# A change to a kernel

A Trainium2 kernel in Tile. Each change is traced through the code before it is run; then its result is given, and at the end why.

## The kernel

This version passes the check below. Parts that the changes do not touch are left out, as marked.

~~~python
from contextlib import ExitStack
import concourse.bass as bass
import concourse.tile as tile
from concourse import mybir
from concourse.masks import make_identity
from concourse._compat import with_exitstack
FP = mybir.dt.float32
BF = mybir.dt.bfloat16
I32 = mybir.dt.int32
AF = mybir.ActivationFunctionType
ALU = mybir.AluOpType
AX = mybir.AxisListType
PSUM = bass.MemoryType.PSUM
P = 128
LN_EPS = 1e-5
ATT_EPS = 1e-7
RMS_EPS = 1e-5
NEG = -1.0e30
LOW = -3.0e38
ET = mybir.EngineType
BIAS = {"PE": 0.0, "DVE": 0.3, "ACT": 0.0, "POOL": 0.0, "SP": 0.0}
class Val:
    def __init__(self, kind, tile=None):
        self.kind, self.t = kind, tile
        self.users, self.end, self.slot = 0, 0.0, None
        self.parts = {}
class Op:
    def __init__(self, engs, fn, vals, pri, late, size, table):
        self.engs, self.fn, self.vals, self.pri, self.late = engs, fn, vals, pri, late
        self.size, self.table = size, table
        self.preds, self.succs, self.waits = set(), [], 0
        self.ready, self.fin, self.eng = 0.0, 0.0, None
class Plan:
    HOP = 0.2
    LULL, PART, FILL = 0.6, 0.7, 0.22
    def __init__(self, slots, pairs):
        self.free = {k: [[0.0, t] for t in ts] for k, ts in slots.items()}
        self.pairs = [[0.0, 0.0, t] for t in pairs]
        self.ops = []
        self.table = "ln"
        self.sent = 0
        self.log, self.fills = [], []
    def op(self, engs, fn, r=(), w=(), pri=0.0, late=None, after=(), hold=(), size=0.0,
           table=None):
        vals = list(hold)
        for v in hold:
            v.users += 1
        o = Op(dict(engs), fn, vals, pri, late, size, table)
        o.preds.update(after)
        for how, items in ((0, r), (1, w)):
            for it in items:
                v, part = it if isinstance(it, tuple) else (it, None)
                if v not in vals:
                    vals.append(v)
                    v.users += 1
                hit = v.parts if part is None else [p for p in (part, None) if p in v.parts]
                for p in hit:
                    o.preds.update(v.parts[p][0])
                    if how:
                        o.preds.update(v.parts[p][1])
        for how, items in ((0, r), (1, w)):
            for it in items:
                v, part = it if isinstance(it, tuple) else (it, None)
                if how:
                    if part is None:
                        v.parts = {}
                    v.parts[part] = ([o], [])
                else:
                    if part is None and v.parts:
                        for p in v.parts:
                            v.parts[p][1].append(o)
                    else:
                        v.parts.setdefault(part, ([], []))[1].append(o)
        o.preds.discard(o)
        self.ops.append(o)
        return o
# ... lines 77 to 90 left out
    def pick(self, v, t):
        got = self.room(v)
        return min((max(a, t), sib, a, i, h) for a, sib, i, h in got)
    def take(self, v, t):
        at, _, _, i, h = self.pick(v, t)
        if v.kind == "b1":
            v.t = self.pairs[i][2][:, h, :]
            self.pairs[i][h] = None
        elif v.kind == "b2":
            v.t = self.pairs[i][2]
            self.pairs[i][0] = self.pairs[i][1] = None
        else:
            v.t = self.free[v.kind][i][1]
            self.free[v.kind][i][0] = None
        v.slot = (i, h)
    def give(self, v):
        i, h = v.slot
        if v.kind == "b1":
            self.pairs[i][h] = v.end
        elif v.kind == "b2":
            self.pairs[i][0] = self.pairs[i][1] = v.end
        else:
            self.free[v.kind][i][0] = v.end
    def run(self):
# ... lines 115 to 122 left out
        while left:
# ... lines 124 to 141 left out
            o.fn({"PE": self.nc.tensor, "DVE": self.nc.vector, "ACT": self.nc.scalar,
                  "POOL": self.nc.gpsimd, "SP": self.nc.sync}[e])
# ... lines 144 to 146 left out
            left -= 1
            for v in o.vals:
                v.users -= 1
                v.end = max(v.end, o.fin)
# ... lines 151 to 160 left out
    def lull(self, t0, t1):
        n = int(((t1 - t0) * self.PART - 0.1) / self.FILL)
        free = [(p[h], i, h) for i, p in enumerate(self.pairs) for h in range(2)
                if p[h] is not None and p[h] <= t0 + 0.1]
        if t1 - t0 < self.LULL or n < 1 or t0 < 2.5 or not free:
            return
        _, i, h = min(free)
        for _ in range(n):
            self.nc.tensor.matmul(self.pairs[i][2][:, h, 0 : self.idle.shape[1]], self.idle, self.idle,
                                  start=True, stop=True)
        self.pairs[i][h] = t0 + n * self.FILL
        self.fills.append((t0, t1, n))
    def choose(self, ready, clock, keep):
        now = min(clock.values())
        kept = set()
        cand = {e: [] for e in clock}
        for o in ready:
            at = o.ready
            need = [v for v in o.vals if v.kind and v.slot is None]
            ok = True
            if need:
# ... lines 182 to 196 left out
                for v in need:
                    at = max(at, self.pick(v, at)[0])
            e = min(o.engs, key=lambda e: max(clock[e], at) + o.engs[e] + BIAS[e])
            cand[e].append((max(clock[e], at), o))
        best = None
        for e, cs in cand.items():
            if not cs:
                continue
            first = min(s for s, _ in cs)
            for s, o in cs:
                if s <= first + 0.15:
# ... lines 208 to 212 left out
def block_pass(
# ... lines 214 to 216 left out
    over,
    x: bass.AP,
    W: bass.AP,
    Wi: bass.AP,
    Wf: bass.AP,
    Wg: bass.AP,
    conv_i: bass.AP,
    conv_f: bass.AP,
    g_norm: bass.AP,
    Wo: bass.AP,
    gate_w: bass.AP,
    expert_bias: bass.AP,
    w1: bass.AP,
    w2: bass.AP,
    w3: bass.AP,
    out: bass.AP,
):
    nc = tc.nc
    B, T, C = x.shape
    NB = T // P
    NH = W.shape[0] - 3 * C
    HS = C // NH
    HV = HS + 1
    NG = NH // 4
    NE, _, HID = w1.shape
    CK = conv_i.shape[1]
    PAD = CK - 1
    FCH = [(f, min(P, HID - f)) for f in range(0, HID, P)]
    NF_ = len(FCH)
    HD = NF_ * P
    assert C == P
    HT = B // 2 * NB
    ALL = (2 * HT * P + NE * (P - 1)) // P
    NS = min(most, ALL)
    tagn = "all" if over is None else ""
    GR = 4
    RW = C + 1
    NROW = 2 * HT * P
    FIRST, PER = 12, 1
    assert T == 4 * P and C == P and HS == 8 and NH == 16
    const = ctx.enter_context(tc.tile_pool(name="const", bufs=1))
    psum = ctx.enter_context(tc.tile_pool(name="psum", bufs=1, space=PSUM))
    def tile_of(shape, nm, dt=FP):
        return const.tile(shape, dt, tag=nm, name=nm)
    def many(nm, n, shape, dt=FP):
        return [tile_of(shape, f"{nm}{k}", dt) for k in range(n)]
    banks = psum.tile([P, 8, T], FP, tag="ps", name="ps")
    pairs_ps = [banks[:, 2 * k : 2 * k + 2, :] for k in range(4)]
    vt = many("v", 2, [P, NB, NH // 2, 3, HV])
    ot = many("vo", 2, [P, 6, NH // 2, 3, HV])
    gst = [tile_of([P, 2, 4, T], f"gst{k}", BF) for k in range(2)]
    padt = many("pd", 4, [P, PAD + T])
    xkt = many("xk", 4, [P, NB, RW])
    wst = many("ws", 6, [P, HID + HD])
    plan = Plan(
        {
            "k2": many("k2_", 16, [P, T]),
            "k4": many("k4_", 6, [P, 2 * T]),
            "dec": many("dec", 3, [P, 2 * T]),
            "v": vt, "vo": ot, "gs": gst, "pad": padt,
            "ws": wst,
            "ab": many("ab", 3, [P, P]),
            "lq": many("lq", 2, [P, 2, NB * NH]),
            "rest": many("rest", 2, [P, NB * NH]),
            "G3": many("G3_", 2, [P, 3, NB * NH], BF),
            "GT": many("GT_", 2, [NB * NH, 3, P], BF),
            "st": many("st", 6, [P, NB, 10]),
            "yb": many("yb", 3, [P, 2, NB * 4 * 2 * HV]),
            "xb": many("xb", 4, [P, GR, RW]),
            "y": many("y", 10, [P, C]),
            **{f"xk{k}": xkt[k : k + 1] for k in range(4)},
            "sm": many("sm", 28, [P, (NB + 1) * NE]),
            "big": many("big", 1, [P, NS * NE]),
            "of": many("of", 2, [P, NS], I32),
            "sl": many("slt", 4, [P, 2 * NB], I32),
            "h2": many("h2_", 6, [P, 2, NB * NE]),
            "hot": many("hot", 2, [P, NB + 1, NE], BF),
        },
        pairs_ps,
    )
    plan.nc = nc
    op = plan.op
    def fixed(shape, nm, dt=FP):
        return Val(None, tile_of(shape, nm, dt))
    def new(kind):
        return Val(kind)
    def ve(n, ps=False):
        return 0.12 + n * (0.00098 if ps else 0.0009)
    def act(n):
        return 0.215 + n * 0.00071
    def pool(n):
        return 0.3 + n * 0.0019
    def either(n):
        return {"DVE": ve(n, True), "ACT": act(n)}
    def flex(n):
        return {"DVE": ve(n) + 0.1, "POOL": pool(n)}
    def pe(n, passes=2):
        return passes * (0.03 + n * 0.0008)
    def pb(n):
        return 0.03 + n * 0.0006
    def copy(e, dst, src):
        if e is nc.scalar:
            e.copy(dst, src)
        else:
            e.tensor_copy(dst, src)
    def fours(t):
        return t.rearrange("p (n c) -> p n c", n=NB)
    xs = [fixed([P, NB, C], f"x{b}") for b in range(B)]
    wnat = new("k2")
    wT = fixed([P, 4, P], "wT")
    wfk = fixed([P, CK, C], "wfk")
    gnat = fixed([NE, C], "gnat")
    gT = fixed([P, NE], "gT")
    bias8 = fixed([P, NE], "bias8")
    we = fixed([P, NF_, NE, C], "we")
    hw = fixed([P, 4, C], "hw")
    cw = fixed([P, 2, CK], "cw")
    gn = fixed([P, 1], "gn")
    gn2 = fixed([P, 1], "gn2")
    zero = fixed([P, RW], "zero")
    ident, ones, upto, after_, negm = (
        fixed([P, P], nm) for nm in ("ident", "ones", "upto", "after", "negm")
    )
    negm4 = fixed([P, 4, P], "negm4", BF)
    identb, upto_b, ones_b = (fixed([P, P], nm, BF) for nm in ("identb", "upto_b", "ones_b"))
    mhalf, aeps = fixed([P, 1], "mhalf"), fixed([P, 1], "aeps")
    kidx, jidx, eidx = fixed([P, NB], "kidx"), fixed([P, NS], "jidx"), fixed([P, NE], "eidx")
    hsel = fixed([P, NG], "hsel")
    slots_v = [Val(None, t) for t in vt + ot + gst + padt + xkt]
    slots_w = [Val(None, t) for t in wst]
    xg = [Val(None, tc.dram_tile([ALL * P, RW], FP, name=f"xg{tagn}{k}")) for k in range(4)]
    yg = [Val(None, tc.dram_tile([NROW, C], FP, name=f"yg{tagn}{k}")) for k in range(4)]
    plan.idle = ones.t
    def sp(fn, r=(), w=(), pri=0.0, late=2.2, after=(), cost=0.5, size=0.1, q="SP"):
        return op({q: cost}, fn, r, w, pri, late, after, size=size)
    PRE, LATER, INIT = -5000.0, -4000.0, -2500.0
    sp(lambda e: e.dma_start(out=xs[0].t, in_=x[0].rearrange("(n p) c -> p n c", p=P)),
       w=[xs[0]], pri=PRE, size=1.3)
    sp(lambda e: (
        e.dma_start(out=fours(wnat.t)[:, 0:3, :], in_=W[0 : 3 * C, :].rearrange("(k p) c -> p k c", p=P)),
        e.dma_start(out=fours(wnat.t)[:NH, 3, :], in_=W[3 * C : 3 * C + NH, :]),
    ), w=[wnat], pri=PRE + 1, cost=1.0, size=1.0)
    for b in range(1, B):
        sp(lambda e, b=b: e.dma_start(out=xs[b].t, in_=x[b].rearrange("(n p) c -> p n c", p=P)),
           w=[xs[b]], pri=PRE + 2 + b, size=1.3)
    def pl(fn, r=(), w=(), pri=PRE, n=128):
        return op({"POOL": pool(n)}, fn, r, w, pri)
    pl(lambda e: make_identity(nc, ident.t), w=[ident], n=300)
    pl(lambda e: e.affine_select(
        out=upto.t, in_=ones.t, pattern=[[1, P]], compare_op=ALU.is_ge, fill=0.0,
        base=0, channel_multiplier=-1), r=[ones], w=[upto], pri=PRE + 2)
    pl(lambda e: e.affine_select(
        out=after_.t, in_=ones.t, pattern=[[-1, P]], compare_op=ALU.is_gt, fill=0.0,
        base=0, channel_multiplier=1), r=[ones], w=[after_], pri=PRE + 3)
    op({"DVE": 0.2}, lambda e: e.memset(mhalf.t, -0.5), w=[mhalf], pri=PRE - 1)
    op({"DVE": 0.2}, lambda e: e.memset(aeps.t, ATT_EPS), w=[aeps], pri=PRE + 1)
    op({"DVE": ve(P)}, lambda e: e.tensor_scalar(negm.t, upto.t, -NEG, NEG, ALU.mult, ALU.add),
       r=[upto], w=[negm], pri=INIT)
    op({"DVE": ve(T)}, lambda e: e.tensor_copy(
        negm4.t, negm.t.unsqueeze(1).to_broadcast([P, 4, P])), r=[negm], w=[negm4], pri=INIT)
    op({"DVE": ve(P)}, lambda e: e.tensor_copy(identb.t, ident.t), r=[ident], w=[identb], pri=INIT)
    op({"DVE": ve(P)}, lambda e: e.tensor_reduce(
        hsel.t, ident.t.rearrange("p (j g d) -> p g j d", g=NG, d=HS), AX.XY, ALU.add),
       r=[ident], w=[hsel], pri=INIT)
    for k, t in enumerate(padt):
        pl(lambda e, t=t: e.memset(t[:, 0:PAD], 0.0), w=[slots_v[6 + k]], n=32, pri=-600.0)
    for k, t in enumerate(xkt):
        pl(lambda e, t=t, k=k: e.iota(
            t[:, :, C : C + 1].rearrange("p n o -> p (n o)").bitcast(I32), pattern=[[P, NB]],
            base=k % 2 * HT * P + k // 2 * T, channel_multiplier=1), w=[slots_v[10 + k]], n=32, pri=-600.0)
    pl(lambda e: (
        e.memset(zero.t[:, 0:C], 0.0),
        e.iota(zero.t[:, C : C + 1].bitcast(I32), pattern=[[0, 1]], base=NROW,
               channel_multiplier=0),
    ), w=[zero], n=128, pri=LATER + 1)
    for k, t in enumerate(wst):
        pl(lambda e, t=t: e.memset(t[:, 2 * HID :], 0.0), w=[slots_w[k]], n=32, pri=-600.0)
    pl(lambda e: e.memset(ones_b.t, 1.0), w=[ones_b], n=64, pri=-600.0)
    op({"DVE": ve(P)}, lambda e: e.tensor_tensor(upto_b.t, upto.t, ident.t, ALU.subtract),
       r=[upto, ident], w=[upto_b], pri=-600.0)
    pl(lambda e: e.iota(kidx.t, pattern=[[P, NB]], base=0, channel_multiplier=0,
                        allow_small_or_imprecise_dtypes=True), w=[kidx], n=32, pri=-600.0)
    pl(lambda e: e.iota(jidx.t, pattern=[[1, NS]], base=0, channel_multiplier=0,
                        allow_small_or_imprecise_dtypes=True), w=[jidx], n=32, pri=-600.0)
    pl(lambda e: e.iota(eidx.t, pattern=[[1, NE]], base=-NE, channel_multiplier=0,
                        allow_small_or_imprecise_dtypes=True), w=[eidx], n=32, pri=-600.0)
    def initial(mark):
        for k, t in enumerate(vt):
            op({"POOL": 1.2}, lambda e, t=t: (
                e.memset(t, 0.0), e.memset(t[:, :, :, 0::2, HS:HV], 1.0)),
               w=[slots_v[k]], pri=INIT + 20 * k, after=mark)
        for k, t in enumerate(ot):
            op({"POOL": 1.3}, lambda e, t=t: e.memset(t, 0.0), w=[slots_v[2 + k]],
               pri=INIT + 1 + 20 * k, after=mark)
        for k, t in enumerate(gst):
            for u in range(2):
                op({"DVE": 1.76}, lambda e, t=t, u=u: e.memset(t[:, u], 1.0 - 2.0 * u),
                   w=[(slots_v[4 + k], u)], pri=INIT + 2 + u + 20 * k, after=mark)
    warm = new("b1")
    for k in range(14):
        op({"PE": 0.45}, lambda e: e.matmul(
            warm.t[:, 0:P], ones.t, ones.t, start=True, stop=True), r=[ones], w=[warm], pri=INIT)
    pw = new("b1")
    op({"PE": 0.8}, lambda e: [
        e.transpose(fours(pw.t)[:, k, :], fours(wnat.t)[:, k, :], ident.t) for k in range(3)
    ] + [e.transpose(fours(pw.t)[:, 3, :NH], fours(wnat.t)[:NH, 3, :], ident.t[:NH, :NH])],
# ... lines 423 to 426 left out
    def later(mark):
        a = [mark]
        sp(lambda e: (
            e.dma_start(out=gnat.t, in_=gate_w),
            e.dma_start(out=bias8.t, in_=expert_bias.partition_broadcast(P)),
        ), w=[gnat, bias8], pri=LATER, after=a, cost=1.0)
        sp(lambda e: (
            e.dma_start(out=cw.t[:, 0, :], in_=conv_i), e.dma_start(out=cw.t[:, 1, :], in_=conv_f),
            e.dma_start(out=gn.t, in_=g_norm.unsqueeze(1)),
        ), w=[cw, gn], pri=LATER + 1, after=a, cost=1.5)
        for k, w in enumerate((Wi, Wf, Wg, Wo)):
            sp(lambda e, k=k, w=w: e.dma_start(out=hw.t[:, k, :], in_=w), w=[(hw, k)],
               pri=LATER + 2 + k, after=a, size=0.4)
        big = []
        def piece(fn, r, w, size, pri):
            big.append(sp(fn, r=r, w=w, pri=pri, size=size, after=a + big[-1:]))
        def cleared(k):
            n = (NS + 2) // 3
            for c in range(0, NS, n):
                m = min(n, NS - c)
                piece(lambda e, c=c, m=m, k=k: e.dma_start(
                    out=xg[k].t[c * P : (c + m) * P].rearrange("(n p) c -> p n c", p=P),
                    in_=zero.t.unsqueeze(1).to_broadcast([P, m, RW])),
                    [zero], [(xg[k], c)], 2.5, LATER + 10 + k)
        cleared(0)
        for x_ in range(0, NE, 2):
            for k, (f0, fn) in enumerate(FCH):
                piece(lambda e, k=k, f0=f0, fn=fn, x_=x_: e.dma_start(
                    out=we.t[:fn, k, x_ : x_ + 2, :],
                    in_=w2[x_ : x_ + 2, f0 : f0 + fn, :].rearrange("e f c -> f e c")),
                    [], [(we, (k, x_))], 1.0, LATER + 11)
        for k in range(1, 4):
            cleared(k)
        pw2 = new("b1")
        op({"PE": 0.2}, lambda e: e.transpose(pw2.t[:, 0:NE], gnat.t, ident.t[:NE, :NE]),
           r=[gnat, ident], w=[pw2], pri=LATER)
        op({"DVE": 0.2}, lambda e: e.tensor_copy(gT.t, pw2.t[:, 0:NE]), r=[pw2], w=[gT], pri=LATER)
        op({"DVE": 0.2}, lambda e: e.tensor_scalar(gn2.t, gn.t, -0.5, None, ALU.mult),
           r=[gn], w=[gn2], pri=LATER)
        dg = new("k2")
        op({"POOL": pool(T)}, lambda e: e.tensor_tensor(
            dg.t.rearrange("p (k c) -> p k c", k=CK),
            ident.t.unsqueeze(1).to_broadcast([P, CK, C]),
            cw.t[:, 1, :].unsqueeze(2).to_broadcast([P, CK, C]), ALU.mult),
           r=[ident, cw], w=[dg], pri=-600.0)
        pc = new("b1")
        op({"PE": pe(T)}, lambda e: e.matmul(pc.t, ones.t, dg.t, start=True, stop=True),
           r=[ones, dg], w=[pc], pri=-600.0)
        op({"DVE": ve(T, True)}, lambda e: e.tensor_tensor(
            wfk.t, pc.t.rearrange("p (k c) -> p k c", k=CK),
            hw.t[:, 1, :].unsqueeze(1).to_broadcast([P, CK, C]), ALU.mult),
           r=[pc, hw], w=[wfk], pri=-600.0)
    def normed(b, dst, part, pri, start=()):
        st = new("st")
        xb = xs[b]
        for n in range(NB):
            op({"DVE": 0.21}, lambda e, n=n: e.bn_stats(st.t[:, n, 0:6], xb.t[:, n, :]),
               r=[xb], w=[(st, n)], pri=pri, after=start)
        op({"DVE": 0.3}, lambda e: [e.bn_aggr(st.t[:, n, 6:8], st.t[:, n, 0:6]) for n in range(NB)],
           r=[st], w=[st], pri=pri)
# ... lines 487 to 490 left out
        op({"DVE": 0.2}, lambda e: e.scalar_tensor_tensor(
            st.t[:, :, 8], st.t[:, :, 6], -1.0, st.t[:, :, 9], ALU.mult, ALU.mult), r=[st], w=[(st, "b")], pri=pri)
        last = None
        for n in range(NB):
            to = lambda n=n: dst.t[:, part * T + n * P : part * T + (n + 1) * P]
            last = op({"DVE": 0.32, "ACT": 0.4}, lambda e, n=n, to=to: (
                e.activation(to(), xb.t[:, n, :], AF.Identity, scale=st.t[:, n, 9:10], bias=st.t[:, n, 8:9])
                if e is nc.scalar else
                e.tensor_scalar(to(), xb.t[:, n, :], st.t[:, n, 9:10], st.t[:, n, 8:9], ALU.mult, ALU.add)),
               r=[st, xb], w=[(dst, part * NB + n)], pri=pri)
        return last
    def turned(src, part, dst, at, pri):
        ps = new("b1")
        op({"PE": 0.46}, lambda e: [
            e.transpose(ps.t[:, n * P : (n + 1) * P],
                        src.t[:, part * T + n * P : part * T + (n + 1) * P], ident.t)
            for n in range(NB)
        ], r=[(src, part * NB + n) for n in range(NB)] + [ident], w=[ps], pri=pri, hold=[dst])
        op(either(T), lambda e: copy(e, dst.t[:, at : at + T], ps.t), r=[ps], w=[(dst, part)], pri=pri)
    pairs = [(i, j) for j in range(NB - 1) for i in range(j + 1, NB)]
    NF = NB - 1
# ... lines 512 to 515 left out
    def gates(b, pri):
# ... lines 517 to 524 left out
        qT, kf, lq, v = new("k2"), new("k2"), new("lq"), new("v")
        op({"PE": 2 * pe(T)}, lambda e: [
            e.matmul(pp.t[:, w, :], wT.t[:, w, :], xnT.t, start=True, stop=True) for w in range(2)
        ], r=[wT, xnT], w=[pp], pri=pri, hold=[qT, kf])
        pr = new("b2")
        wg = wT.t.rearrange("p k c -> p (k c)")[:, 2 * P : 3 * P + NH]
        p4 = lambda: pr.t.rearrange("p k (u c) -> p (k u) c", u=2)
        op({"PE": 1.05}, lambda e: [
            e.matmul(p4()[:, n, 0 : P + NH], xnT.t[:, n * P : (n + 1) * P], wg, start=True, stop=True)
            for n in range(NB)
        ], r=[wT, xnT], w=[pr], pri=pri, hold=[lq, v])
        op(either(T), lambda e: copy(e, qT.t, pp.t[:, 0, :]), r=[pp], w=[qT], pri=pri)
        op(either(T), lambda e: copy(e, kf.t, pp.t[:, 1, :]), r=[pp], w=[kf], pri=pri)
# ... lines 538 to 540 left out
        op({"DVE": 0.45}, lambda e: (
            e.tensor_scalar(lo(), r4(), 0.0, None, ALU.min),
            e.scalar_tensor_tensor(ng(), lo(), 2.0, r4(), ALU.mult, ALU.subtract),
        ), r=[pr], w=[lq], pri=pri)
        lns.append(op({"ACT": 0.6}, lambda e: (
            e.activation(lq.t[:, 1, :], lq.t[:, 1, :], AF.Exp),
            e.activation(lq.t[:, 1, :], lq.t[:, 1, :], AF.Ln, bias=ones.t[:, 0:1]),
# ... lines 548 to 555 left out
        pg = new("b1")
        G3, rest, ab = new("G3"), new("rest"), new("ab")
        op({"PE": 0.9}, lambda e: (
            e.matmul(pg.t[:, 0:n0], upto.t, lq.t[:, 0, :], start=True, stop=True),
            e.matmul(pg.t[:, n0 : n0 + n1], after_.t, lq.t[:, 0, 0:n1], start=True, stop=True),
            e.matmul(pg.t[:, n0 + n1 : n0 + n1 + n2], ones.t, lq.t[:, 0, NH : NH + n2],
                     start=True, stop=True),
        ), r=[upto, after_, ones, lq], w=[pg], pri=pri, hold=[G3, rest, ab])
        gv = lambda t: t.rearrange("p (g j n) -> p g j n", g=NG, n=NB)
        ge = lambda: pg.t[:, 0:n0].rearrange("p (n j g) -> p g j n", n=NB, g=NG)
        op({"DVE": 0.85}, lambda e: (
            e.tensor_copy(gv(G3.t[:, 0, :]), ge()),
            e.tensor_tensor(gv(rest.t), ge(), gv(G3.t[:, 0, :]), ALU.subtract),
            e.tensor_copy(G3.t[:, 1, :], rest.t),
            e.tensor_tensor(G3.t[:, 2, :], rest.t, G3.t[:, 1, :], ALU.subtract),
        ), r=[pg], w=[G3, rest], pri=pri)
        op({"ACT": 0.3}, lambda e: e.activation(ab.t, pg.t[:, NH : NH + P], AF.Exp),
           r=[pg], w=[ab], pri=pri)
        p3, GT = new("b1"), new("GT")
        p3v = lambda: p3.t[0 : NB * NH, 0 : 3 * P].rearrange("p (r t) -> p r t", r=3)
        op({"PE": 0.35}, lambda e: [
            e.matmul(p3v()[:, k, :], G3.t[:, k, :], identb.t, start=True, stop=True) for k in range(3)
        ], r=[G3, identb], w=[p3], pri=pri, hold=[GT])
# ... lines 579 to 602 left out
    ROUND = (((0, 0, 4),), ((1, 1, 3), (3, 3, 1)), ((2, 2, 2),))
    AT = {(t, 0): (0, t * P) for t in range(NB)}
# ... lines 605 to 618 left out
            def go(e):
                for k in range(2):
                    e.matmul(pd.t[:, k, :], identb.t, negm4.t, start=True, stop=False)
                for hh in range(4):
                    for k in range(2):
                        r, t = 32 * (2 * half + k), slice(hh * P, (hh + 1) * P)
                        e.matmul(pd.t[:, k, t], gs.t[r : r + 6, 0, g, t], gs.t[r : r + 6, 1, g, t],
                                 start=False, stop=(hh == 3))
# ... lines 627 to 636 left out
            def go(e):
                c = 0
                for s, t0, tn in ROUND[rnd]:
                    for hh in range(4):
                        r = slice(32 * hh, 32 * hh + 32)
                        e.matmul(sps[hh // 2].t[:, hh % 2, c : c + tn * P],
                                 kT.t[r, s * P : (s + 1) * P], qT.t[r, t0 * P : (t0 + tn) * P],
                                 start=True, stop=True)
                    c += tn * P
# ... lines 646 to 764 left out
    def spaced(e):
        if plan.sent:
            e.memset(dummy, 0.0)
        plan.sent = 2
    def seqs(q):
        return list(range(q * B // 2, (q + 1) * B // 2))
    routed = {}
    over_v = Val(None, over and over[0])
    firsts = {}
    def route(gen, q, i, pri):
        nm = f"{gen}_{q}"
        xn, xnT = new("k2"), new("k2")
# ... lines 777 to 784 left out
        def wide(c):
            return c.unsqueeze(2).to_broadcast([P, NB, NE])
        def each(c):
            return c.unsqueeze(1).to_broadcast([P, NB, NE])
        def sm():
            return new("sm")
        def dve(fn, r, w, pri=pri, cost=0.2):
            return op({"DVE": cost}, fn, r, w, pri=pri)
        sc, mx, key, best, tmp, tk, mk, tp = (sm() for _ in range(8))
# ... lines 794 to 809 left out
        for k, h in enumerate((hot1, hot2)):
# ... lines 811 to 816 left out
            dve(lambda e: e.tensor_tensor(g3(tmp.t), g3(tmp.t), each(eidx.t), ALU.mult), [tmp, eidx], [tmp])
            dve(lambda e: e.tensor_reduce(cv(best), g3(tmp.t), AX.X, ALU.min), [tmp], [best])
            dve(lambda e, h=h: e.tensor_tensor(g3(h()), wide(cv(best)), each(eidx.t), ALU.is_equal),
                [best, eidx], [(hots, k)])
        dve(lambda e: (
            e.tensor_tensor(hot.t[:, 0:NB, :], g3(hot1()), g3(hot2()), ALU.add),
            e.memset(hot.t[:, NB, :], 0.0),
        ), [hots], [hot], cost=0.25)
        pp = new("b1")
        def ranks(e):
            hf = hot.t.rearrange("p n e -> p (n e)")
            e.matmul(pp.t[:, 0 : (NB + 1) * NE], upto_b.t, hf, start=True, stop=False)
            for mm in range(NB):
                e.matmul(
                    pp.t[:, (mm + 1) * NE : (NB + 1) * NE].rearrange("p (n e) -> p n e", e=NE), ones_b.t,
                    hot.t[:, mm, :].unsqueeze(1).to_broadcast([P, NB - mm, NE]),
                    start=False, stop=(mm == NB - 1))
        op({"PE": 0.27}, ranks, r=[hot, upto_b, ones_b], w=[pp], pri=pri)
        xk = [new(f"xk{2 * i + k}") for k in range(2)]
        sel = new("h2")
# ... lines 837 to 848 left out
        def blocks(count, r):
            dve(lambda e: e.tensor_tensor(
                c3(), count().unsqueeze(2).to_broadcast([P, NE, NB]),
                kidx.t.unsqueeze(1).to_broadcast([P, NE, NB]), ALU.is_gt), [r, kidx], [cm])
            dve(lambda e: e.tensor_reduce(ce(nb), c3(), AX.X, ALU.add), [cm], [nb])
            dve(lambda e: e.tensor_tensor_scan(
                ce(end), ones.t[:, 0:NE], ce(nb), 0.0, ALU.mult, ALU.add), [ones, nb], [end])
        def owners(last, ex):
            past = new("big")
            p3 = lambda: past.t.rearrange("p (j e) -> p j e", e=NE)
            dve(lambda e: e.tensor_tensor(
                p3(), jidx.t.unsqueeze(2).to_broadcast([P, NS, NE]),
                ce(last).unsqueeze(1).to_broadcast([P, NS, NE]), ALU.is_ge), [jidx, last], [past],
                pri=pri + 2, cost=0.35)
            dve(lambda e: e.tensor_reduce(ex.t[:, 0:NS], p3(), AX.X, ALU.add), [past], [ex],
                pri=pri + 2, cost=0.35)
        if i == 0:
            blocks(tots, pp)
# ... lines 867 to 877 left out
        else:
# ... lines 879 to 889 left out
            dve(lambda e: e.tensor_tensor(g3(place.t), g3(place.t), each(ce(base)), ALU.add), [place, base], [place])
        at, slot = new("h2"), new("sl")
        dve(lambda e: e.tensor_tensor(h4(at), both(place.t), h4(hots), ALU.mult), [place, hots], [at])
        dve(lambda e: e.tensor_reduce(k2(tp), h4(at), AX.X, ALU.add), [at], [tp])
        dve(lambda e: e.tensor_copy(slot.t, tp.t[:, 0 : 2 * NB]), [tp], [slot])
        xgv = xg[2 * (gen - 1) + q]
        offs, puts, ins = routed.setdefault((gen, q), (new("of"), [], []))
        def put(e, n, k):
            spaced(e)
            d = e.indirect_dma_start(
                out=xgv.t, out_offset=bass.IndirectOffsetOnAxis(ap=slot.t[:, k * NB + n : k * NB + n + 1], axis=0),
                in_=xk[k].t[:, n, :], in_offset=None)
            tc.declare_no_dep(d.ins, group=f"put_{tagn}{nm}", reason="no two tokens have the same place")
            tc.add_to_no_dep_group(f"put_{tagn}{nm}", d.ins)
            ins.append(d.ins)
        for n in range(NB):
            for k in range(2):
                puts.append(op({"POOL": 1.25}, lambda e, n=n, k=k: put(e, n, k),
                               r=[xk[k], slot, xgv], late=1.6,
                               pri=CH[q] + 10.0 - 2 * i if gen == 2 else pri + 4 - 3 * i))
        if i == 0:
            return
        tot, ex1 = sm(), sm()
        dve(lambda e: e.tensor_scalar(
            ce(tot), ce(end), end0.t[:, NE - 1 : NE], None, ALU.add), [end, end0], [tot], pri=pri + 2)
        if over is not None:
            dve(lambda e: e.tensor_tensor(over[0], over[0], tot.t[:, NE - 1 : NE], ALU.max),
                [tot, over_v], [over_v], pri=1000.0)
        owners(tot, ex1)
        dve(lambda e: e.scalar_tensor_tensor(
            ex0.t[:, 0:NS], ex0.t[:, 0:NS], float(NE), ex0.t[:, 0:NS], ALU.is_lt, ALU.mult),
            [ex0], [ex0], pri=pri + 2)
        dve(lambda e: e.tensor_tensor(ex1.t[:, 0:NS], ex1.t[:, 0:NS], ex0.t[:, 0:NS], ALU.add),
            [ex0, ex1], [ex1], pri=pri + 2)
        dve(lambda e: e.tensor_scalar(
            offs.t, ex1.t[:, 0:NS], float(NE - 1), float(C), ALU.min, ALU.mult), [ex1], [offs],
            pri=pri + 2, cost=0.25)
    sent = {}
    def turn(gen, q, j):
        n = FIRST + j // PER
        return [done[min(n, B * NG - 1)]] if (gen, q) == (1, 0) else []
    def experts(gen, q, pri):
        nm = f"{gen}_{q}"
        offs, puts, pins = routed[gen, q]
        xgv, ygv = xg[2 * (gen - 1) + q], yg[2 * (gen - 1) + q]
        wf = we.t.rearrange("p k e c -> p (k e c)")
        scat, sins, seconds = [], [], []
        regs, rows = {}, {}
        why = "the expert was limited to the last"
        for u in range((NS + GR - 1) // GR):
            n = min(GR, NS - u * GR)
            xb, xT = new("xb"), new("k2")
            p0 = pri + 3.0 * u
            def load(e, xb=xb, u=u, n=n):
                ld = e.dma_start(
                    out=xb.t[:, 0:n, :],
                    in_=xgv.t[u * GR * P : (u * GR + n) * P, :].rearrange("(n p) c -> p n c", p=P))
                for i in pins:
                    tc.add_manual_dep(
                        ld.ins, i.name,
                        mybir.DependencyInfo(mybir.DependencyClass.Sync, mybir.DependencyReason.DATA),
                        reason="every row is in its place")
            sp(load, r=[xgv], w=[xb], pri=p0 - 4.0, after=puts, size=1.3)
            px = new("b1")
            op({"PE": 0.11 * n}, lambda e, xb=xb, px=px, n=n: [
                e.transpose(px.t[:, k * P : (k + 1) * P], xb.t[:, k, 0:C], ident.t) for k in range(n)
            ], r=[xb, ident], w=[px], pri=p0 - 1.0, hold=[xT])
            op(either(n * P), lambda e, px=px, xT=xT, n=n: copy(e, xT.t[:, 0 : n * P], px.t[:, 0 : n * P]),
               r=[px], w=[xT], pri=p0 - 1.0)
            for k in range(n):
                j = u * GR + k
                pj = pri + 0.75 * j
                if j % 2 == 0:
                    def load_regs(e, j=j):
                        m = min(2, NS - j)
                        _, vals = nc.values_load_multi_w_load_instructions(
                            offs.t[0:1, j : j + m], engines=[ET.PE], min_val=0,
                            max_val=(NE - 1) * C, skip_runtime_bounds_check_because=why)
                        for d in range(m):
                            regs[j + d] = nc.s_assert_within(
                                vals[d], 0, (NE - 1) * C, skip_runtime_bounds_check_because=why)
                    rl = op({"PE": 0.1}, load_regs, r=[offs], pri=pj - 1.5,
                            after=seconds[j - 6 : j - 5] if j >= 6 else [])
                    def load_rows(e, j=j):
                        m = min(2, NS - j)
                        _, vals = nc.values_load_multi_w_load_instructions(
                            offs.t[0:1, j : j + m], engines=[ET.SP], min_val=0,
                            max_val=(NE - 1) * C, skip_runtime_bounds_check_because=why)
                        for d in range(m):
                            rows[j + d] = nc.s_assert_within(
                                vals[d], 0, (NE - 1) * C, skip_runtime_bounds_check_because=why)
                    rw = op({"SP": 0.6}, load_rows, r=[offs], pri=pj - 6.5)
                ws = new("ws")
                sp(lambda e, j=j, ws=ws: [
                    e.dma_start(out=ws.t[:, w * HID : (w + 1) * HID],
                                in_=wn.rearrange("e c f -> (e c) f")[bass.ds(rows[j], P), :])
                    for w, wn in enumerate((w1, w3))
                ], w=[ws], pri=pj - 6.0, after=[rw], size=1.3, cost=0.8)
                early = bool(turn(gen, q, j)) and turn(gen, q, j)[0] is not done[B * NG - 1]
                ph, sl, th, hT, hp, y = (new(t) for t in ("b2", "k2", "k2", "k2", "b1", "y"))
                op({"PE": 1.33}, lambda e, k=k, ph=ph, xT=xT, ws=ws: [
                    e.matmul(ph.t[:, w, kk * P : (kk + 1) * P],
                             ws.t[:, w * HID + kk * P : w * HID + (kk + 1) * P],
                             xT.t[:, k * P : (k + 1) * P], start=True, stop=True)
                    for w in range(2) for kk in range(NF_)
                ], r=[xT, ws] + slots_w, w=[ph], pri=pj, after=turn(gen, q, j), hold=[sl, hT] + [th] * early)
                if early:
                    tanhs.append(op({"ACT": act(HD)}, lambda e, ph=ph, th=th: e.activation(
                        th.t[:, 0:HD], ph.t[:, 0, 0:HD], AF.Tanh, scale=0.5),
                        r=[ph], w=[th], pri=pj, table=("exp", "silu")))
                    op({"DVE": ve(HD, True)}, lambda e, ph=ph, th=th, sl=sl: e.scalar_tensor_tensor(
                        sl.t[:, 0:HD], th.t[:, 0:HD], 1.0, ph.t[:, 0, 0:HD], ALU.add, ALU.mult),
                       r=[th, ph], w=[sl], pri=pj)
                else:
                    silus.append(op({"ACT": act(HD)}, lambda e, ph=ph, sl=sl: e.activation(
                        sl.t[:, 0:HD], ph.t[:, 0, 0:HD], AF.Silu),
                        r=[ph], w=[sl], pri=pj, table=("silu",)))
                op({"DVE": ve(HD, True) + 0.03}, lambda e, ph=ph, sl=sl, hT=hT: e.tensor_tensor(
                    hT.t[:, 0:HD], sl.t[:, 0:HD], ph.t[:, 1, 0:HD], ALU.mult),
                   r=[sl, ph], w=[hT], pri=pj)
                seconds.append(op({"PE": 0.68}, lambda e, j=j, hp=hp, hT=hT: [
                    e.matmul(hp.t[:, 0:C], hT.t[0:fn, kk * P : (kk + 1) * P],
                             wf[0:fn, bass.ds(regs[j] + kk * NE * C, C)],
                             start=(kk == 0), stop=(kk == NF_ - 1)) for kk, (f0, fn) in enumerate(FCH)
                ], r=[hT, we], w=[hp], pri=pj - 0.3, after=[rl], hold=[y]))
                half = 0.5 if early else 1.0
                op({"ACT": 0.27, "DVE": ve(C, True)}, lambda e, hp=hp, y=y, half=half: (
                    e.activation(y.t, hp.t[:, 0:C], AF.Copy, scale=half)
                    if e is nc.scalar else
                    e.tensor_scalar(y.t, hp.t[:, 0:C], half, None, ALU.mult)
                ), r=[hp], w=[y], pri=pj - 0.3)
                def scatter(e, k=k, xb=xb, y=y):
                    spaced(e)
                    d = e.indirect_dma_start(
                        out=ygv.t, out_offset=bass.IndirectOffsetOnAxis(
                            ap=xb.t[:, k, C : C + 1].bitcast(I32), axis=0),
                        in_=y.t, in_offset=None, bounds_check=NROW - 1, oob_is_err=False)
                    tc.declare_no_dep(d.ins, group=f"row_{tagn}{nm}", reason="no two results have the same row")
                    tc.add_to_no_dep_group(f"row_{tagn}{nm}", d.ins)
                    sins.append(d.ins)
                scat.append(op({"POOL": 1.05}, scatter, r=[y, xb], pri=pj - 0.3, late=2.3))
        sent[gen, q] = (scat, sins)
    def combine(gen, q, i, pri, store):
        scat, sins = sent[gen, q]
        ygv, b = yg[2 * (gen - 1) + q], seqs(q)[i]
        for k in range(2):
            yk = new("k2")
            def load(e, k=k, yk=yk):
                r0 = k * HT * P + i * T
                ld = e.dma_start(
                    out=fours(yk.t), in_=ygv.t[r0 : r0 + T, :].rearrange("(n p) c -> p n c", p=P))
                for s in sins:
                    tc.add_manual_dep(
                        ld.ins, s.name,
                        mybir.DependencyInfo(mybir.DependencyClass.Sync, mybir.DependencyReason.DATA),
                        reason="every result is in its row")
            sp(load, r=[ygv], w=[yk], pri=pri, after=scat, size=1.3, q="ACT" if store and k else "SP")
            op(flex(T) if store else {"DVE": ve(T)}, lambda e, yk=yk: e.tensor_tensor(xs[b].t, xs[b].t, fours(yk.t), ALU.add),
               r=[yk, xs[b]], w=[xs[b]], pri=pri)
# ... lines 1049 to 1051 left out
    def hgrn(b, pri):
# ... lines 1053 to 1056 left out
        acc, ft, fg, sg, u, o, o2 = (new("k2") for _ in range(7))
        op({"PE": pe(T)}, lambda e: e.matmul(pi.t, hw.t[:, 0, :], xnT.t[:, PAD:], start=True, stop=True),
           r=[(hw, 0), xnT], w=[pi], pri=pri, hold=[acc])
        op({"PE": CK * pe(T)}, lambda e: [
            e.matmul(pf.t, wfk.t[:, k, :], xnT.t[:, k : k + T], start=(k == 0), stop=(k == CK - 1))
            for k in range(CK)
        ], r=[wfk, xnT] + slots_v[6:10], w=[pf], pri=pri, hold=[ft])
        op({"PE": pe(T)}, lambda e: e.matmul(pg.t, hw.t[:, 2, :], xnT.t[:, PAD:], start=True, stop=True),
           r=[(hw, 2), xnT], w=[pg], pri=pri, hold=[sg])
        op(either(T), lambda e: (
            e.activation(acc.t, pi.t, AF.Copy, scale=cw.t[:, 0, PAD:CK]) if e is nc.scalar else
# ... lines 1068 to 1073 left out
        op({"ACT": act(T)}, lambda e: e.activation(ft.t, pf.t, AF.Tanh, scale=0.5),
           r=[pf], w=[ft], pri=pri, table=("silu", "exp"))
        silus.append(op({"ACT": act(T)}, lambda e: e.activation(u.t, acc.t, AF.Silu),
                        r=[acc], w=[u], pri=pri, table=("silu",)))
        op({"ACT": act(T), "DVE": ve(T)}, lambda e: (
# ... lines 1079 to 1082 left out
        op({"DVE": 1.1}, lambda e: e.tensor_tensor_scan(o.t, fg.t, u.t, 0.0, ALU.mult, ALU.add),
           r=[fg, u], w=[o], pri=pri)
        silus.append(op({"ACT": act(T)}, lambda e: e.activation(sg.t, pg.t, AF.Silu),
                        r=[pg], w=[sg], pri=pri + 1, table=("silu",)))
        op({"ACT": act(T)}, lambda e: e.activation(o2.t, o.t, AF.Square), r=[o], w=[o2], pri=pri)
# ... lines 1088 to 1090 left out
        cols = lambda n: slice(n * P, (n + 1) * P)
        op({"PE": 0.79}, lambda e: [
            e.matmul(pss.t[:, n : n + 1], o2.t[:, cols(n)], ones.t[:, 0:1], start=True, stop=True)
            for n in range(NB)
        ], r=[o2, ones], w=[pss], pri=pri)
        op({"PE": 4 * pe(P)}, lambda e: [
            e.matmul(pq.t[:, cols(n)], sg.t[:, cols(n)], hw.t[:, 3, :], start=True, stop=True)
            for n in range(NB)
# ... lines 1099 to 1111 left out
    with tc.manual_schedule():
# ... lines 1113 to 1120 left out
        CH = (-1000.0, -500.0)
        for b in range(B):
# ... lines 1123 to 1126 left out
            route(1, b // 2, b % 2, CH[b // 2] + 6 - b % 2)
        for gen in (1, 2):
            for q in range(2):
                experts(gen, q, 100.0 * (2 * gen + q))
                for i in range(2):
                    combine(gen, q, i, CH[q] + i, gen == 2)
                    if gen == 1:
                        hgrn(seqs(q)[i], CH[q] + i)
                        route(2, q, i, CH[q] + (1.0 if i == 0 else 5.0))
# ... lines 1136 to 1143 left out
def kernel_body(tc, *aps):
    nc = tc.nc
    with tc.tile_pool(name="over", bufs=1) as pool:
        over = [pool.tile([P, 1], dt, tag=nm, name=nm) for nm, dt in (("over", FP), ("redo", I32))]
        block_pass(tc, 20, over, *aps)
        redo = nc.values_load(over[1][0:1, 0:1], min_val=0, max_val=1,
                              skip_runtime_bounds_check_because="the flag is 0 or 1")
        with tc.If(redo > 0):
            block_pass(tc, 23, None, *aps)
_INS = [
# ... lines 1154 to 1157 left out
_OUTS = [((4, 512, 128), "float32")]
def kernel(**inputs):
# ... lines 1160 to 1166 left out
    for name in _INS:
        a = _np.ascontiguousarray(inputs[name])
        arrays[f"in_{name}_dram"] = a
        args.append(nc.dram_tensor(f"in_{name}_dram", a.shape, _mybir.dt.from_np(a.dtype), kind="ExternalInput").ap())
    for i, (shape, dtype) in enumerate(_OUTS):
        dt = _mybir.dt.from_np(_np.dtype(dtype))
        args.append(nc.dram_tensor(f"out_{i}_dram", shape, dt, kind="ExternalOutput").ap())
# ... lines 1174 to 1179 left out
~~~

## The check

Each version is built for the chip and then run in the instruction-level simulator with its race detector on. The run must end, and the outputs must be finite and agree with the reference within bounds. A version can fail by a data race, a semaphore race, a deadlock, NaN or inf, wrong values, a read of memory that it has not written, or a refusal by the build. The simulator fills memory that was never written with NaN and refuses most reads of bytes that still belong to an earlier tile. Tile gives a tile its slot at its first write; tiles of one tag take their slots in the order in which the code first writes them, while other ready work may be reordered; a deadlock over slots is found when the kernel is built. The race detector takes semaphore waits and drains, with what follows from them, as order. Queue order serves between TensorE's matmuls and transposes, except in the row-tile case below; on another engine it does not order a compute instruction's write after an earlier compute instruction's read, whatever the distance. It also counts as data races, when nothing orders them, two engines on one PSUM bank and 32-partition quadrant, reads included; two matmuls from different row tiles of one tiling mode into one bank and quadrant; and two Pool instructions in which different Q7 cores both read or both write the same 16 partitions, the cores being counted from each operand's start partition. A wait on an engine's compute instruction covers its earlier compute instructions. Most reads of SBUF or PSUM bytes last written under another tensor's name are refused, padding included.

## Change 1, to the kernel above

~~~diff
--- before.py
+++ after.py
@@ -267,7 +267,7 @@
     gst = [tile_of([P, 2, 4, T], f"gst{k}", BF) for k in range(2)]
     padt = many("pd", 4, [P, PAD + T])
     xkt = many("xk", 4, [P, NB, RW])
-    wst = many("ws", 6, [P, HID + HD])
+    wst = many("ws", 5, [P, 2 * HID + HD])
     plan = Plan(
         {
             "k2": many("k2_", 16, [P, T]),
@@ -328,7 +328,7 @@
     gnat = fixed([NE, C], "gnat")
     gT = fixed([P, NE], "gT")
     bias8 = fixed([P, NE], "bias8")
-    we = fixed([P, NF_, NE, C], "we")
+    we = fixed([P, NE, HD], "we")
     hw = fixed([P, 4, C], "hw")
     cw = fixed([P, 2, CK], "cw")
     gn = fixed([P, 1], "gn")
@@ -343,7 +343,6 @@
     kidx, jidx, eidx = fixed([P, NB], "kidx"), fixed([P, NS], "jidx"), fixed([P, NE], "eidx")
     hsel = fixed([P, NG], "hsel")
     slots_v = [Val(None, t) for t in vt + ot + gst + padt + xkt]
-    slots_w = [Val(None, t) for t in wst]
     xg = [Val(None, tc.dram_tile([ALL * P, RW], FP, name=f"xg{tagn}{k}")) for k in range(4)]
     yg = [Val(None, tc.dram_tile([NROW, C], FP, name=f"yg{tagn}{k}")) for k in range(4)]
     plan.idle = ones.t
@@ -389,8 +388,8 @@
         e.iota(zero.t[:, C : C + 1].bitcast(I32), pattern=[[0, 1]], base=NROW,
                channel_multiplier=0),
     ), w=[zero], n=128, pri=LATER + 1)
-    for k, t in enumerate(wst):
-        pl(lambda e, t=t: e.memset(t[:, 2 * HID :], 0.0), w=[slots_w[k]], n=32, pri=-600.0)
+    last = FCH[-1][1]
+    pl(lambda e: e.memset(we.t[last:, :, HD - C :], 0.0), w=[(we, "rest")], n=700, pri=-600.0)
     pl(lambda e: e.memset(ones_b.t, 1.0), w=[ones_b], n=64, pri=-600.0)
     op({"DVE": ve(P)}, lambda e: e.tensor_tensor(upto_b.t, upto.t, ident.t, ALU.subtract),
        r=[upto, ident], w=[upto_b], pri=-600.0)
@@ -452,7 +451,7 @@
         for x_ in range(0, NE, 2):
             for k, (f0, fn) in enumerate(FCH):
                 piece(lambda e, k=k, f0=f0, fn=fn, x_=x_: e.dma_start(
-                    out=we.t[:fn, k, x_ : x_ + 2, :],
+                    out=we.t[:fn, x_ : x_ + 2, k * C : (k + 1) * C],
                     in_=w2[x_ : x_ + 2, f0 : f0 + fn, :].rearrange("e f c -> f e c")),
                     [], [(we, (k, x_))], 1.0, LATER + 11)
         for k in range(1, 4):
@@ -932,9 +931,9 @@
         nm = f"{gen}_{q}"
         offs, puts, pins = routed[gen, q]
         xgv, ygv = xg[2 * (gen - 1) + q], yg[2 * (gen - 1) + q]
-        wf = we.t.rearrange("p k e c -> p (k e c)")
+        wf = we.t.rearrange("p e f -> p (e f)")
         scat, sins, seconds = [], [], []
-        regs, rows = {}, {}
+        rows = {}
         why = "the expert was limited to the last"
         for u in range((NS + GR - 1) // GR):
             n = min(GR, NS - u * GR)
@@ -960,16 +959,6 @@
                 j = u * GR + k
                 pj = pri + 0.75 * j
                 if j % 2 == 0:
-                    def load_regs(e, j=j):
-                        m = min(2, NS - j)
-                        _, vals = nc.values_load_multi_w_load_instructions(
-                            offs.t[0:1, j : j + m], engines=[ET.PE], min_val=0,
-                            max_val=(NE - 1) * C, skip_runtime_bounds_check_because=why)
-                        for d in range(m):
-                            regs[j + d] = nc.s_assert_within(
-                                vals[d], 0, (NE - 1) * C, skip_runtime_bounds_check_because=why)
-                    rl = op({"PE": 0.1}, load_regs, r=[offs], pri=pj - 1.5,
-                            after=seconds[j - 6 : j - 5] if j >= 6 else [])
                     def load_rows(e, j=j):
                         m = min(2, NS - j)
                         _, vals = nc.values_load_multi_w_load_instructions(
@@ -984,7 +973,7 @@
                     e.dma_start(out=ws.t[:, w * HID : (w + 1) * HID],
                                 in_=wn.rearrange("e c f -> (e c) f")[bass.ds(rows[j], P), :])
                     for w, wn in enumerate((w1, w3))
-                ], w=[ws], pri=pj - 6.0, after=[rw], size=1.3, cost=0.8)
+                ] + [e.dma_start(out=ws.t[:, 2 * HID :], in_=wf[:, bass.ds(rows[j] * NF_, HD)])], r=[we], w=[ws], pri=pj - 6.0, after=[rw], size=2.0, cost=1.2)
                 early = bool(turn(gen, q, j)) and turn(gen, q, j)[0] is not done[B * NG - 1]
                 ph, sl, th, hT, hp, y = (new(t) for t in ("b2", "k2", "k2", "k2", "b1", "y"))
                 op({"PE": 1.33}, lambda e, k=k, ph=ph, xT=xT, ws=ws: [
@@ -992,7 +981,7 @@
                              ws.t[:, w * HID + kk * P : w * HID + (kk + 1) * P],
                              xT.t[:, k * P : (k + 1) * P], start=True, stop=True)
                     for w in range(2) for kk in range(NF_)
-                ], r=[xT, ws] + slots_w, w=[ph], pri=pj, after=turn(gen, q, j), hold=[sl, hT] + [th] * early)
+                ], r=[xT, ws], w=[ph], pri=pj, after=turn(gen, q, j), hold=[sl, hT] + [th] * early)
                 if early:
                     tanhs.append(op({"ACT": act(HD)}, lambda e, ph=ph, th=th: e.activation(
                         th.t[:, 0:HD], ph.t[:, 0, 0:HD], AF.Tanh, scale=0.5),
@@ -1007,11 +996,11 @@
                 op({"DVE": ve(HD, True) + 0.03}, lambda e, ph=ph, sl=sl, hT=hT: e.tensor_tensor(
                     hT.t[:, 0:HD], sl.t[:, 0:HD], ph.t[:, 1, 0:HD], ALU.mult),
                    r=[sl, ph], w=[hT], pri=pj)
-                seconds.append(op({"PE": 0.68}, lambda e, j=j, hp=hp, hT=hT: [
+                seconds.append(op({"PE": 0.68}, lambda e, hp=hp, hT=hT, ws=ws: [
                     e.matmul(hp.t[:, 0:C], hT.t[0:fn, kk * P : (kk + 1) * P],
-                             wf[0:fn, bass.ds(regs[j] + kk * NE * C, C)],
+                             ws.t[0:fn, 2 * HID + kk * C : 2 * HID + (kk + 1) * C],
                              start=(kk == 0), stop=(kk == NF_ - 1)) for kk, (f0, fn) in enumerate(FCH)
-                ], r=[hT, we], w=[hp], pri=pj - 0.3, after=[rl], hold=[y]))
+                ], r=[hT, ws], w=[hp], pri=pj - 0.3, hold=[y]))
                 half = 0.5 if early else 1.0
                 op({"ACT": 0.27, "DVE": ve(C, True)}, lambda e, hp=hp, y=y, half=half: (
                     e.activation(y.t, hp.t[:, 0:C], AF.Copy, scale=half)
~~~

### Trace

1. The diff in order.
 - `wst`: 6 tiles of `HID + HD` columns become 5 of `2 * HID + HD`, tag family `ws`.
 - `we`: `[P, NF_, NE, C]` becomes `[P, NE, HD]`.
 - `slots_w` goes, with the six memsets of `t[:, 2 * HID :]`.
 - New Pool memset of `we.t[last:, :, HD - C :]`, part `"rest"`, where `last = FCH[-1][1]`.
 - The w2 loads write `we.t[:fn, x_ : x_ + 2, k * C : (k + 1) * C]`.
 - `wf` flattens `(e f)`; `regs`, `load_regs` and `rl` go.
 - The `ws` load gains a third DMA, SBUF to SBUF, at column `rows[j] * NF_`, with `r=[we]`.
 - The first matmuls drop `slots_w`; the second ones read `ws` instead of `we`.

2. Sizes. `HID` is not printed. The six first matmuls implied by cost 1.33 at about 0.22 each, and three at 0.68, suggest `NF_ = 3`, `HD = 384`. `HID` then lies in 257..384. Three chunks are used below; the layout algebra holds for any `NF_`.

3. Layout of `we`. Expert e, chunk k is now at flat column `e * HD + k * C`. `rows[j]` holds `e * C`, because `offs` is the expert number times `float(C)`. So `rows[j] * NF_ = e * NF_ * C = e * HD`. For e = 0 the slice is 0..383. For e = 3 it starts at 1152. For the last expert it ends at `(NE - 1) * HD + HD = NE * HD`, exactly the row's end. No access leaves the tensor, and later dimensions stay inside a partition.

4. Contents of the copy. Column `2 * HID + kk * C` of `ws` receives chunk kk of the selected expert. The second matmul reads `ws.t[0:fn, 2 * HID + kk * C : ...]` against `hT.t[0:fn, ...]`: both start at partition 0, with equal contraction counts, in SBUF. The product is the old one.

5. Is every byte the copy reads written? It takes all 128 partitions. Chunks 0 and 1 have `fn = 128` and are filled. The last chunk fills partitions 0..last-1, and the memset fills last..127 for all experts in columns `HD - C`..`HD`. Together they cover the tensor. The copy has `r=[we]` without a part, so `hit` takes every part, `"rest"` included, and Tile tracks the accesses. Does the memset collide with the w2 loads? They meet at partition `last` but share none.

6. Do the first matmuls read unwritten bytes now that the zeroing is gone? For w = 1, kk = 2 the columns are `HID + 256`..`HID + 384`. Those from `2 * HID` on used to be the zero tail, and now fall in the w2 copy, since `HID + HD <= 2 * HID + HD`. They are written by a DMA of the same op before the read. For w = 0 the tail falls in w3's columns. The odd finite products land only on output partitions `fn` and up of the last chunk. `hT.t[0:fn, ...]` excludes them, so neither NaN nor a wrong term enters.

7. Waits removed with the blocks. `after=[rl]` protected only the PE register use. `slots_w` ordered the zeroing. The second matmul now has `r=[hT, ws]`, so the plan keeps `ws` until it finishes, and the reload of a slot also gets the tile's access tracking. `seconds` is still appended and now has no printed reader.

8. Could five slots lock? One `ws` lives from its load through the first matmuls to the second. The second needs `hp` in PSUM; `y` is held with it. It takes no new `ws`. With tiles j = 0..4 holding five slots, j = 5 waits for second 0, which depends on `hT`, and that on first 0. No edge returns to load 5. `sl` and `hT` are taken at the first matmul as before. The loads also wait for `we`; its pieces depend on `zero` and earlier pieces, not on experts. `room`, `run` and part of `choose` are left out, so their reservation rules cannot be traced.

9. The new DMA is issued on SP. Its source offset is on the free dimension, and source and destination are both FP, so no cast is needed. The Trainium skill's page on DMA says that completion order is not queue order; here the consumers depend on the tile. The three DMAs write columns 0..HID-1, HID..2*HID-1 and from 2*HID, which are disjoint. `rows` is loaded on SP, the issuing engine. The multiply becomes a register expression there.

10. Space with NE = 8, HID = 341 as a trial. Old `ws`: 6 * 725 * 4 = 17400. New: 5 * 1066 * 4 = 21320, a growth of 3920. `we` stays at 12288. The plan's tiles summed before: k2 32768, k4 24576, dec 12288, v 6912, vo 10368, gs 16384, pad 8240, xk 8256, ws 17400, yb 6912, xb 8256, y 5120, sm 4480, the smaller tags near 8960: about 170920. Fixed tiles add xs 8192, wT, wfk and hw 6144, we 12288, and about 5640 of constants: near 203180. The new total is near 207100 and with padding below 208000, against about 208 KiB usable. It fits on the printed tiles, by about 5000 bytes; unprinted tiles such as `dummy` cannot be added.

11. Is the memset operand legal? It starts at partition `last = HID - (NF_ - 1) * P`. At HID = 320 that is 64, at 352 it is 96, at 341 it is 85. The Trainium skill gives quadrants of 32 partitions but states no start-partition rule for a Pool write. An unaligned start is the kind of operand a builder could refuse, and the deciding value is not printed. This stays open and is the largest risk. Also, the lambda reads `last` at run time; `normed` and `owners` bind their own `last`, and no printed line of `block_pass` itself rebinds it.

12. Neighbours on Pool. The memset writes only `we`, in SBUF. The adjacent Pool ops write other tiles (`zero`, `ones_b`, `kidx`). The second pass under `tc.If` rebuilds the same structure with 23 slots; `big` grows by only 96 bytes.

13. Weighing. Values, coverage, order and slot release all close on printed lines. The riskiest new access is the copy of all 128 partitions of `we`, closed by `r=[we]` with the `"rest"` memset. The competing failure is a build refusal over a start at `last` if HID is not aligned, then over space or unseen lines. The printed lines show no certain fault, so a pass is forecast narrowly.

Verdict before the run: it passes the check (chance of passing: 54 in 100).

### Result

The version passed the check. It also gave the right result on a Trainium2 chip.

## Why change 1 passed

A near version read memory that it had not written, or went out of bounds:

~~~text
RuntimeError: Attempt to read data for sbuf tensor we_197 (id: 138) accessed memory that's partially uninitialized
~~~

From that version to this one:

~~~diff
--- before.py
+++ after.py
@@ -389,4 +389,6 @@
                channel_multiplier=0),
     ), w=[zero], n=128, pri=LATER + 1)
+    last = FCH[-1][1]
+    pl(lambda e: e.memset(we.t[last:, :, HD - C :], 0.0), w=[(we, "rest")], n=700, pri=-600.0)
     pl(lambda e: e.memset(ones_b.t, 1.0), w=[ones_b], n=64, pri=-600.0)
     op({"DVE": ve(P)}, lambda e: e.tensor_tensor(upto_b.t, upto.t, ident.t, ALU.subtract),
~~~

The riskiest new access is the third DMA of each `ws` load, `wf[:, bass.ds(rows[j] * NF_, HD)]`. It reads all 128 partitions of one expert's `HD` columns of `we`. The w2 loads fill `we.t[:fn, ...]`, so in each expert's last chunk the partitions from `last` up get no data. `e.memset(we.t[last:, :, HD - C :], 0.0)` fills exactly that rectangle for every expert. Its part `(we, "rest")` is covered by the copy's `r=[we]`, so the copy is ordered after it.

The near version differs only by these two lines, and its message names a read of `we_197` that is "partially uninitialized". The message does not name the instruction. The likely reader is this copy, since no other printed read of `we` remains. The rule, that bytes never written may as a rule not be read, comes from the check.

In the kernel before the change the second matmul read `wf[0:fn, ...]`, so the gap was never touched. By the code the zeros reach no output: the second matmul reads `ws.t[0:fn, ...]`. The first matmuls run past `2 * HID` by `HD - HID`, fewer than 128 columns, into chunk 0, which has all its partitions. How the near version behaves on a chip is not run.

The column is right too: `rows[j]` is `e * C`, times `NF_` gives `e * HD`.

The trace in hindsight. The forecast was right. Step 5 decided it: the w2 loads and the memset together cover what the copy reads, and `r=[we]` includes `"rest"`; step 13 names that access and line. Step 2 infers `NF_ = 3` from costs, and step 10 tries HID = 341 and NE = 8, so 207100 bytes is a trial figure; its addition holds when recounted. Step 8 leaves `room`, `run` and part of `choose` untraced. The result settles the doubts about the memset's start at `last` (step 11), the space (step 10), a lock over five slots (step 8) and the register product `rows[j] * NF_` (step 9).

To carry over. When a read limited to `[0:fn]` is replaced by a copy of all 128 partitions, check that the ragged last chunk's remaining partitions are written for every expert and that the copy depends on that write, even where later reads ignore those bytes.
